# A change to a kernel

A Trainium2 kernel in Tile. Each change is traced through the code before it is run; then its result is given, and at the end why.

## The inputs

From the reference program:

~~~python
kernel_name = 'mk_prb_d1_jaxref_r4_6372e9'
_drawn_inputs = setup_inputs
def setup_inputs(seed: int=0):
    np.random.seed(seed)
    _w = jnp.asarray
    def _L0_attn_setup():
        import jax, jax.numpy as jnp
        import numpy as np
        EMBED_DIM = 256
        NUM_HEADS = 16
        HEAD_DIM = EMBED_DIM // NUM_HEADS
        NUM_FEATS = 64
        YAT_EPS = 0.1
        BATCH = 4
        SEQ = 1024
        def _spherical_features(x, projection):
            x_norm = x / (jnp.linalg.norm(x, axis=-1, keepdims=True) + 1e-08)
            proj = jnp.einsum('bhsd,hfd->bhsf', x_norm, projection)
            return jax.nn.relu(proj) + YAT_EPS
        key = jax.random.key(seed)
        ks = jax.random.split(key, 6)
        s = 1.0 / np.sqrt(EMBED_DIM)
        return {'x': jax.random.normal(ks[0], (BATCH, SEQ, EMBED_DIM), jnp.float32), 'Wq': jax.random.normal(ks[1], (EMBED_DIM, EMBED_DIM), jnp.float32) * s, 'bq': jnp.zeros((EMBED_DIM,), jnp.float32), 'Wk': jax.random.normal(ks[2], (EMBED_DIM, EMBED_DIM), jnp.float32) * s, 'bk': jnp.zeros((EMBED_DIM,), jnp.float32), 'Wv': jax.random.normal(ks[3], (EMBED_DIM, EMBED_DIM), jnp.float32) * s, 'bv': jnp.zeros((EMBED_DIM,), jnp.float32), 'Wo': jax.random.normal(ks[4], (EMBED_DIM, EMBED_DIM), jnp.float32) * s, 'bo': jnp.zeros((EMBED_DIM,), jnp.float32), 'projection': jax.random.normal(ks[5], (NUM_HEADS, NUM_FEATS, HEAD_DIM), jnp.float32)}
    _L0_attn_in = _L0_attn_setup()
    def _L0_ffn_setup():
        import jax, jax.numpy as jnp
        import numpy as np
        NUM_EXPERTS = 8
        TOP_K = 2
        CAP_RATIO = 1.25
        INIT_STD = 0.02
        key = jax.random.key(seed)
        k1, k2, k3, k4 = jax.random.split(key, 4)
        B, T, H, F = (4, 512, 256, 1024)
        x = jax.random.normal(k1, (B, T, H), jnp.float32)
        router_w = jax.random.normal(k2, (NUM_EXPERTS, H), jnp.float32) * INIT_STD
        w1 = jax.random.normal(k3, (NUM_EXPERTS, H, F), jnp.float32) * INIT_STD
        w2 = jax.random.normal(k4, (NUM_EXPERTS, F, H), jnp.float32) * INIT_STD
        return {'x': x, 'router_w': router_w, 'w1': w1, 'w2': w2}
    _L0_ffn_in = _L0_ffn_setup()
    _d = {'L0_attn_x': _L0_attn_in['x'], 'L0_attn_Wq': _L0_attn_in['Wq'], 'L0_attn_bq': _L0_attn_in['bq'], 'L0_attn_Wk': _L0_attn_in['Wk'], 'L0_attn_bk': _L0_attn_in['bk'], 'L0_attn_Wv': _L0_attn_in['Wv'], 'L0_attn_bv': _L0_attn_in['bv'], 'L0_attn_Wo': _L0_attn_in['Wo'], 'L0_attn_bo': _L0_attn_in['bo'], 'L0_attn_projection': _L0_attn_in['projection'], 'L0_ffn_router_w': _L0_ffn_in['router_w'], 'L0_ffn_w1': _L0_ffn_in['w1'], 'L0_ffn_w2': _L0_ffn_in['w2']}
    _x0 = _d['L0_attn_x']
    _d['L0_attn_x'] = jax.random.normal(jax.random.fold_in(jax.random.key(seed), 1), (8, 1024, 256), dtype=_x0.dtype)
    del _x0
    return _d
def setup_inputs(seed=0):
    import zlib
    import numpy as np
    out = dict(_drawn_inputs(seed))
    spreads = {'L0_attn_bq': (0.0, 0.8),
     'L0_attn_bk': (0.0, 0.8),
     'L0_attn_bv': (0.0, 0.1),
     'L0_attn_bo': (0.0, 0.1)}
    factors = {'L0_attn_Wq': 5.889, 'L0_attn_Wk': 5.289, 'L0_attn_Wv': 2.89, 'L0_attn_projection': 8.0}
    for name, (base, spread) in spreads.items():
        noise = np.random.default_rng([zlib.crc32(name.encode()), seed]).standard_normal(out[name].shape)
        drawn = base * np.exp(spread * noise) if base else spread * noise
        out[name] = jnp.asarray(drawn.astype(out[name].dtype))
    for name, factor in factors.items():
        out[name] = (out[name] * factor).astype(out[name].dtype)
    return out
~~~

## The kernel

This version passes the check below.

~~~python
from contextlib import ExitStack
import concourse.bass as bass
import concourse.tile as tile
from concourse.ap import dram_disjoint_views
from concourse import mybir
from concourse.masks import make_identity
from concourse._compat import with_exitstack
F32 = mybir.dt.float32
F32R = mybir.dt.float32r
BF16 = mybir.dt.bfloat16
I32 = mybir.dt.int32
AF = mybir.ActivationFunctionType
ALU = mybir.AluOpType
AX = mybir.AxisListType
P = 128
B, S, D = 8, 1024, 256
NTOK = B * S
H, HD, NF = 16, 16, 64
E, FF = 8, 1024
CAP = int(1.25 * NTOK * 2 / E) + 1
TPE = -(-CAP // P)
SLOTS = TPE * P
TPH = 4
HB = NTOK // (TPH * P)
QKV_N = 3 * D + E
RT = 8
NV1 = 10
NKP = 3
KACT = True
QDVE = False
NFC = FF // P
MBLOCKS = [(0, 4), (4, 4), (8, 4), (12, 4), (16, 4), (20, 1)]
SKEW = 2
@with_exitstack
def kernel_body(
    ctx: ExitStack,
    tc: tile.TileContext,
    x: bass.AP,
    Wq: bass.AP,
    bq: bass.AP,
    Wk: bass.AP,
    bk: bass.AP,
    Wv: bass.AP,
    bv: bass.AP,
    Wo: bass.AP,
    bo: bass.AP,
    proj: bass.AP,
    router_w: bass.AP,
    w1: bass.AP,
    w2: bass.AP,
    out: bass.AP,
):
    nc = tc.nc
    xf = x.rearrange("b s d -> (b s) d")
    dram = ctx.enter_context(tc.tile_pool(name="dram", bufs=1, space=bass.MemoryType.DRAM))
    xn_d = dram.tile([NTOK + P, D], F32, name="xn_d")
    tbl = dram.tile([E * SLOTS, 2], I32, name="tbl")
    const = ctx.enter_context(tc.tile_pool(name="const", bufs=1))
    ident = const.tile([P, P], F32, name="ident")
    make_identity(nc, ident)
    cnt_f = const.tile([P, E], F32, name="cnt_f")
    nc.vector.memset(cnt_f, 0.0)
    def split(dst_hi, dst_lo, src, neg=False, hi_eng=None):
        sc = -1.0 if neg else 1.0
        nc.scalar.mul(dst_hi, src, sc)
        if neg:
            nc.vector.scalar_tensor_tensor(
                dst_lo, src, -1.0, dst_hi.bitcast(F32), ALU.mult, ALU.subtract
            )
        else:
            nc.vector.tensor_tensor(dst_lo, src, dst_hi.bitcast(F32), ALU.subtract)
    with ExitStack() as actx:
        ac = actx.enter_context(tc.tile_pool(name="ac", bufs=1))
        pst = actx.enter_context(tc.tile_pool(name="pst", bufs=2, space=bass.MemoryType.PSUM))
        psm = actx.enter_context(tc.tile_pool(name="psm", bufs=5, space=bass.MemoryType.PSUM))
        pskv = actx.enter_context(tc.tile_pool(name="pskv", bufs=1, space=bass.MemoryType.PSUM))
        nc.scalar.preload_act_table_set("natural_log_exp_and_others")
        tblv = dram_disjoint_views(tbl, 2 * RT)
        whi = ac.tile([P, 2, QKV_N], F32R, name="whi")
        wlo = ac.tile([P, 2, QKV_N], F32R, name="wlo")
        wohi = ac.tile([P, 2, D], F32R, name="wohi")
        wolo = ac.tile([P, 2, D], F32R, name="wolo")
        bbc = ac.tile([P, 2 * D], F32, name="bbc")
        bobc = ac.tile([P, D], F32, name="bobc")
        phi = ac.tile([P, 4, D], F32R, name="phi")
        plo = ac.tile([P, 4, D], F32R, name="plo")
        c01 = ac.tile([P, 1], F32, name="c01")
        nc.vector.memset(c01, 0.1)
        ufull = ac.tile([P, P], BF16, name="ufull")
        nc.vector.memset(ufull, 1.0)
        ustr = ac.tile([P, P], BF16, name="ustr")
        nc.gpsimd.memset(ustr, 0.0)
        nc.gpsimd.affine_select(
            ustr, ustr, pattern=[[-1, P]], compare_op=ALU.is_ge, fill=1.0, base=0, channel_multiplier=1
        )
        wexp = ac.tile([P, RT, E], F32, name="wexp")
        with tc.tile_pool(name="ini", bufs=1) as ini:
            tinit = ini.tile([P, E * TPE, 2], I32, name="tinit")
            nc.gpsimd.memset(tinit, 0)
            nc.gpsimd.iota(tinit[:, :, 0], pattern=[[0, E * TPE]], base=NTOK, channel_multiplier=1)
            nc.sync.dma_start(
                tbl.rearrange("(e p t) c -> p e t c", e=E, p=P),
                tinit.rearrange("p (e t) c -> p e t c", e=E),
            )
            zrow = ini.tile([P, D], F32, name="zrow")
            nc.gpsimd.memset(zrow, 0.0)
            nc.sync.dma_start(xn_d[NTOK : NTOK + P, :], zrow)
            nc.sync.dma_start(out[NTOK : NTOK + P, :], zrow)
            wexp_i = ini.tile([P, RT, E], I32, name="wexp_i")
            nc.gpsimd.iota(wexp_i, pattern=[[0, RT], [-1, E]], base=E, channel_multiplier=0)
            nc.vector.tensor_copy(wexp, wexp_i)
            wst = ini.tile([P, 2, QKV_N], F32, name="wst")
            for i, w in enumerate((Wq, Wk, Wv)):
                nc.scalar.dma_start(wst[:, :, i * D : (i + 1) * D], w.rearrange("(k p) n -> p k n", p=P))
            wost = ini.tile([P, 2, D], F32, name="wost")
            nc.scalar.dma_start(wost, Wo.rearrange("(k p) n -> p k n", p=P))
            for i, bvec in enumerate((bq, bk)):
                nc.scalar.dma_start(bbc[:, i * D : (i + 1) * D], bvec.partition_broadcast(P))
            nc.scalar.dma_start(bobc, bo.partition_broadcast(P))
            rwt = ini.tile([E, D], F32, name="rwt")
            nc.scalar.dma_start(rwt, router_w)
            prs = ini.tile([NF, 4, 2, 64], F32, name="prs")
            for r in range(2):
                for s in range(4):
                    nc.scalar.dma_start(
                        prs[:, s, r, :].rearrange("f (i d) -> f i d", d=HD),
                        proj[4 * s : 4 * s + 4].rearrange("h f d -> f h d"),
                    )
            for k in range(2):
                pt = pst.tile([P, 512], F32, tag="tr", name="ptr")
                nc.tensor.transpose(pt[:, :E], rwt[:, k * P : (k + 1) * P], ident[:E, :E])
                nc.vector.tensor_copy(wst[:, k, 3 * D :], pt[:, :E])
            for k in range(2):
                split(whi[:, k, :], wlo[:, k, :], wst[:, k, :])
            split(wohi, wolo, wost, neg=True)
            bvc = ini.tile([P, 2], F32, name="bvc")
            nc.scalar.dma_start(bvc, bv.rearrange("(k p) -> p k", p=P), allow_slow_non_contiguous=True)
            bvf = ini.tile([P, 2, P], F32, name="bvf")
            nc.vector.tensor_copy(bvf, bvc.unsqueeze(2).to_broadcast([P, 2, P]))
            pbv = psm.tile([P, 512], F32, tag="mm", name="pbv")
            for k in range(2):
                nc.tensor.matmul(pbv[:, :D], bvf[:, k, :], wost[:, k, :], start=k == 0, stop=k == 1)
            nc.vector.tensor_tensor(bobc, bobc, pbv[:, :D], ALU.add)
            msk = ini.tile([P, 4], F32, name="msk")
            mi = ini.tile([P, 4], I32, name="mi")
            nc.gpsimd.iota(mi, pattern=[[0, 4]], base=0, channel_multiplier=1)
            mi2 = ini.tile([P, 4], I32, name="mi2")
            nc.gpsimd.iota(mi2, pattern=[[1, 4]], base=0, channel_multiplier=0)
            nc.vector.tensor_scalar(mi, mi, 63, 4, ALU.bitwise_and, ALU.logical_shift_right)
            nc.vector.tensor_tensor(msk, mi, mi2, ALU.is_equal)
            for s in range(4):
                pt = pst.tile([P, 512], F32, tag="tr", name="ptp")
                nc.tensor.transpose(pt[:, :NF], prs[:, s].rearrange("f r c -> f (r c)"), ident[:NF, :NF])
                pf = ini.tile([P, 4, NF], F32, name="pf", bufs=2)
                nc.vector.tensor_tensor(
                    pf,
                    pt[:, :NF].unsqueeze(1).to_broadcast([P, 4, NF]),
                    msk.unsqueeze(2).to_broadcast([P, 4, NF]),
                    ALU.mult,
                )
                split(
                    phi[:, s, :].rearrange("p (i f) -> p i f", f=NF),
                    plo[:, s, :].rearrange("p (i f) -> p i f", f=NF),
                    pf,
                )
        wk = actx.enter_context(tc.tile_pool(name="wk", bufs=2))
        v1s = [ac.tile([P, H, 32], F32, name=f"v1_{i}") for i in range(NV1)]
        for v1 in v1s:
            nc.gpsimd.memset(v1, 0.0)
            nc.gpsimd.memset(v1[:, :, 16:17], 1.0)
        kps = [ac.tile([P, H, NF + 1], F32, name=f"kp_{i}") for i in range(NKP)]
        for kp in kps:
            nc.gpsimd.memset(kp[:, :, NF : NF + 1], 1.0)
        nums = [ac.tile([P, 8, 32], F32, name=f"num_{i}") for i in range(2)]
        dens = [ac.tile([P, 8, 32], F32, name=f"den_{i}") for i in range(2)]
        for i in range(2):
            nc.gpsimd.memset(nums[i], 0.0)
            nc.gpsimd.memset(dens[i], 0.0)
        def rsqrt(dst, v, n, tag):
            l = wk.tile([P, n], F32, tag=tag + "l", name="rs_l")
            nc.scalar.activation(l, v, AF.Ln)
            r = wk.tile([P, n], F32, tag=tag + "r", name="rs_r")
            nc.scalar.activation(r, l, AF.Exp, scale=-0.5)
            t = wk.tile([P, n], F32, tag=tag + "t", name="rs_t")
            nc.vector.tensor_tensor(t, r, r, ALU.mult)
            nc.vector.scalar_tensor_tensor(t, t, -0.5, v, ALU.mult, ALU.mult)
            nc.vector.scalar_tensor_tensor(dst, t, 1.5, r, ALU.add, ALU.mult)
        qts = {}
        kvp = {}
        nds = {}
        lgs = {}
        qks = {}
        lns = {}
        xns = {}
        def tiles(ap, hb):
            return ap[hb * TPH * P : (hb + 1) * TPH * P, :].rearrange("(t p) d -> p t d", p=P)
        def stage_l(hb):
            xt = wk.tile([P, TPH, D], F32, tag="xt", name="xt")
            nc.sync.dma_start(xt, tiles(xf, hb))
            st = wk.tile([P, TPH, 6], F32, tag="st", name="st")
            mv = wk.tile([P, TPH, 2], F32, tag="mv", name="mv")
            for t in range(TPH):
                nc.vector.bn_stats(st[:, t, :], xt[:, t, :])
                nc.vector.bn_aggr(mv[:, t, :], st[:, t, :])
            ve = wk.tile([P, TPH], F32, tag="ve", name="ve")
            nc.vector.tensor_scalar(ve, mv[:, :, 1], 1e-5, None, ALU.add)
            rstd = wk.tile([P, TPH], F32, tag="rstd", name="rstd", bufs=6)
            rsqrt(rstd, ve, TPH, "ln")
            nmr = wk.tile([P, TPH], F32, tag="nmean", name="nmean", bufs=6)
            nc.vector.scalar_tensor_tensor(nmr, mv[:, :, 0], -1.0, rstd, ALU.mult, ALU.mult)
            lns[hb] = rstd, nmr
            xn = wk.tile([P, TPH, D], F32, tag="xn", name="xn")
            for t in range(TPH):
                nc.scalar.activation(
                    xn[:, t, :], xt[:, t, :], AF.Identity, bias=nmr[:, t : t + 1], scale=rstd[:, t : t + 1]
                )
            nc.sync.dma_start(tiles(xn_d, hb), xn)
            xns[hb] = xn
            yield 1
        def stage_a(hb):
            b, hh = divmod(hb, 2)
            xn = xns.pop(hb)
            qk = wk.tile([P, TPH, 2 * D], F32, tag="qk", name="qk", bufs=3)
            if hh == 0:
                lgs[b] = wk.tile([P, RT, E], F32, tag="lg", name="lg")
            lg = lgs[b]
            ss = wk.tile([P, TPH, 2 * H], F32, tag="ss", name="ss")
            for tp in range(TPH // 2):
                pt = pst.tile([P, 2, 2, P], F32, tag="tr", name="px")
                for k in range(2):
                    for i in range(2):
                        nc.tensor.transpose(pt[:, k, i, :], xn[:, 2 * tp + i, k * P : (k + 1) * P], ident)
                xhi = wk.tile([P, 2, 2, P], F32R, tag="xhi", name="xhi")
                xlo = wk.tile([P, 2, 2, P], F32R, tag="xlo", name="xlo")
                split(xhi, xlo, pt)
                yield 0.4
                for i in range(2):
                    t = 2 * tp + i
                    pqk = psm.tile([P, 512], F32, tag="mm", name="pqk")
                    pv = psm.tile([P, 512], F32, tag="mm", name="pv")
                    n = 0
                    for k in range(2):
                        for a, w in ((xhi, whi), (xhi, wlo), (xlo, whi)):
                            nc.tensor.matmul(pqk, a[:, k, i, :], w[:, k, 0:512], start=n == 0, stop=n == 5)
                            nc.tensor.matmul(pv[:, : D + E], a[:, k, i, :], w[:, k, 512:], start=n == 0, stop=n == 5)
                            n += 1
                        yield 1.0
                    nc.vector.tensor_tensor(qk[:, t, :], pqk, bbc, ALU.add)
                    v1 = v1s[(hb * TPH + t) % NV1]
                    nc.scalar.copy(v1[:, :, 0:HD], pv[:, :D].rearrange("p (h d) -> p h d", d=HD))
                    nc.scalar.copy(lg[:, hh * TPH + t, :], pv[:, D : D + E])
                    sq = wk.tile([P, 512], F32, tag="sq", name="sq")
                    nc.scalar.activation(sq, qk[:, t, :], AF.Square)
                    nc.vector.tensor_reduce(
                        ss[:, t, :], sq.rearrange("p (h d) -> p h d", d=HD), axis=AX.X, op=ALU.add
                    )
            sv = ss.rearrange("p t h -> p (t h)")
            nc.vector.tensor_scalar(sv, sv, 1e-30, None, ALU.max)
            rs = wk.tile([P, TPH * 2 * H], F32, tag="rs", name="rs")
            rsqrt(rs, sv, TPH * 2 * H, "nm")
            nc.vector.tensor_tensor(rs, rs, sv, ALU.mult)
            nc.vector.tensor_scalar(rs, rs, 1e-8, None, ALU.add)
            rn = wk.tile([P, TPH, 2 * H], F32, tag="rn", name="rn")
            nc.vector.reciprocal(rn.rearrange("p t h -> p (t h)"), rs)
            for t in range(TPH):
                q3 = qk[:, t, :].rearrange("p (h d) -> p h d", d=HD)
                nc.gpsimd.tensor_tensor(q3, q3, rn[:, t, :].unsqueeze(2).to_broadcast([P, 2 * H, HD]), ALU.mult)
            qks[hb] = qk
        def stage_r(b):
            lg = lgs.pop(b)
            tok0 = b * RT * P
            N3 = [P, RT, E]
            def w3(name):
                return wk.tile(N3, F32, tag="r_" + name, name="r_" + name)
            def w2t(name):
                return wk.tile([P, RT], F32, tag="r_" + name, name="r_" + name)
            def bc(a):
                return a.unsqueeze(2).to_broadcast(N3)
            def pick(l, m, name):
                nc.vector.tensor_reduce(m, l, axis=AX.X, op=ALU.max)
                s = w3("s" + name)
                nc.vector.tensor_tensor(s, l, bc(m), ALU.is_equal)
                nc.vector.tensor_tensor(s, s, wexp, ALU.mult)
                iw = w2t("iw" + name)
                nc.vector.tensor_reduce(iw, s, axis=AX.X, op=ALU.max)
                oh = w3("oh" + name)
                nc.vector.tensor_tensor(oh, s, bc(iw), ALU.is_equal)
                return iw, oh
            m1, m2 = w2t("m1"), w2t("m2")
            iw1, oh1 = pick(lg, m1, "1")
            yield 1
            l2 = w3("l2")
            nc.vector.scalar_tensor_tensor(l2, oh1, -3.0e38, lg, ALU.mult, ALU.add)
            iw2, oh2 = pick(l2, m2, "2")
            yield 1
            ex = w3("ex")
            nc.vector.tensor_tensor(ex, lg, bc(m1), ALU.subtract)
            nc.scalar.activation(ex, ex, AF.Exp)
            se = w2t("se")
            nc.vector.tensor_reduce(se, ex, axis=AX.X, op=ALU.add)
            nc.vector.reciprocal(se, se)
            nc.vector.tensor_tensor(ex, ex, bc(se), ALU.mult)
            pr = wk.tile([P, 2, RT], F32, tag="r_pr", name="r_pr")
            tmp = w3("tmp")
            for i, oh in enumerate((oh1, oh2)):
                nc.vector.tensor_tensor(tmp, ex, oh, ALU.mult)
                nc.vector.tensor_reduce(pr[:, i, :], tmp, axis=AX.X, op=ALU.add)
            dn = w2t("dn")
            nc.vector.tensor_tensor(dn, pr[:, 0, :], pr[:, 1, :], ALU.add)
            nc.vector.reciprocal(dn, dn)
            ent = wk.tile([P, RT, 2, 2], I32, tag="r_ent", name="r_ent")
            nc.gpsimd.iota(ent[:, :, :, 0], pattern=[[P, RT], [0, 2]], base=tok0, channel_multiplier=1)
            for i in range(2):
                nc.vector.tensor_tensor(ent[:, :, i, 1].bitcast(F32), pr[:, i, :], dn, ALU.mult)
            yield 1
            am = wk.tile(N3, BF16, tag="r_am", name="r_am")
            nc.vector.tensor_tensor(am, oh1, oh2, ALU.add)
            pp = pst.tile([P, 512], F32, tag="tr", name="pp")
            W = (RT + 1) * E
            nc.tensor.matmul(pp[:, : RT * E], ustr, am.rearrange("p t e -> p (t e)"), start=True, stop=False, skip_group_check=True)
            for t in range(RT):
                n = RT - t
                nc.tensor.matmul(
                    pp[:, (t + 1) * E : W].rearrange("p (n e) -> p n e", e=E),
                    ufull,
                    am[:, t : t + 1, :].to_broadcast([P, n, E]),
                    start=False,
                    stop=t == RT - 1,
                    skip_group_check=True,
                )
            yield 1
            rk = w3("rk")
            nc.vector.tensor_tensor(
                rk,
                pp[:, : RT * E].rearrange("p (t e) -> p t e", e=E),
                cnt_f.unsqueeze(1).to_broadcast(N3),
                ALU.add,
            )
            nc.vector.tensor_tensor(cnt_f, cnt_f, pp[:, RT * E : W], ALU.add)
            rr = wk.tile([P, 2, RT], F32, tag="r_rr", name="r_rr")
            for i, oh in enumerate((oh1, oh2)):
                nc.vector.tensor_tensor(tmp, rk, oh, ALU.mult)
                nc.vector.tensor_reduce(rr[:, i, :], tmp, axis=AX.X, op=ALU.add)
            yield 1
            ri = wk.tile([P, 2, RT], I32, tag="r_ri", name="r_ri")
            nc.vector.tensor_copy(ri, rr)
            lo = wk.tile([P, 2, RT], I32, tag="r_lo", name="r_lo")
            nc.vector.tensor_scalar(lo, ri, P - 1, None, ALU.bitwise_and)
            nc.vector.tensor_scalar(ri, ri, 7, None, ALU.logical_shift_right)
            ad = wk.tile([P, 2, RT], F32, tag="r_ad", name="r_ad")
            nc.vector.scalar_tensor_tensor(ad, lo, float(TPE), ri, ALU.mult, ALU.add)
            for i, iw in enumerate((iw1, iw2)):
                nc.vector.scalar_tensor_tensor(ad[:, i, :], iw, -float(SLOTS), ad[:, i, :], ALU.mult, ALU.add)
            nc.vector.tensor_scalar(rr, rr, float(CAP), 65536.0, ALU.is_ge, ALU.mult)
            adr = wk.tile([P, 2, RT], I32, tag="r_adr", name="r_adr")
            nc.vector.scalar_tensor_tensor(adr, ad, float(E * SLOTS), rr, ALU.add, ALU.add)
            yield 1
            for t in range(RT):
                for i in range(2):
                    nc.gpsimd.indirect_dma_start(
                        tblv[2 * t + i][:, :],
                        bass.IndirectOffsetOnAxis(ap=adr[:, i, t : t + 1], axis=0),
                        ent[:, t, i, :],
                        None,
                        bounds_check=E * SLOTS - 1,
                        oob_is_err=False,
                    )
                yield 0.2
        def stage_b(hb):
            b, hh = divmod(hb, 2)
            qk = qks.pop(hb)
            if hh == 0:
                kvp[b] = pskv.tile([P, 4, NF + 1], F32, tag="kv", name="kv")
            kts = []
            qts[hb] = []
            def stacks(c):
                pt = pst.tile([P, TPH, P], F32, tag="tr", name="pqkt")
                for t in range(TPH):
                    nc.tensor.transpose(pt[:, t, :], qk[:, t, c * P : (c + 1) * P], ident)
                for i in range(2):
                    if c < 2:
                        s = wk.tile([P, TPH, P], F32R, tag="qt", name="qt", bufs=12)
                        qts[hb].append(s)
                    else:
                        s = wk.tile([P, TPH, P], F32R, tag="kt", name="kt", bufs=5)
                        kts.append(s)
                    hi, lo = slice(64 * i, 64 * i + 64), slice(64 - 64 * i, 128 - 64 * i)
                    nc.scalar.copy(s[hi], pt[hi])
                    nc.vector.tensor_tensor(s[lo], pt[hi], s[hi].bitcast(F32), ALU.subtract)
            def kv(t):
                v1 = v1s[(hb * TPH + t) % NV1]
                kp = kps[(hb * TPH + t) % NKP]
                tt = hh * TPH + t
                for g in range(4):
                    for j in range(4):
                        h = 2 * (4 * (g // 2) + j) + g % 2
                        nc.tensor.matmul(
                            kvp[b][32 * j : 32 * j + 32, g, :],
                            v1[:, h, :],
                            kp[:, h, :],
                            start=tt == 0 and g == 0,
                            stop=tt == 7 and g == 3,
                            skip_group_check=True,
                        )
            stacks(2)
            yield 0.43
            stacks(3)
            yield 0.43
            for t in range(TPH):
                kp = kps[(hb * TPH + t) % NKP]
                for s2 in range(2):
                    pf = psm.tile([P, 2, D], F32, tag="mm", name="pf")
                    for i in range(2):
                        s = 2 * s2 + i
                        nc.tensor.matmul(pf[:, i, :], kts[s][:, t, :], phi[:, s, :], start=True, stop=False)
                        nc.tensor.matmul(pf[:, i, :], kts[s][:, t, :], plo[:, s, :], start=False, stop=True)
                    dst = kp[:, 8 * s2 : 8 * s2 + 8, 0:NF]
                    src = pf.rearrange("p i (h f) -> p (i h) f", f=NF)
                    if s2 == 0 or KACT:
                        nc.scalar.activation(dst, src, AF.Relu)
                    else:
                        nc.vector.tensor_scalar(dst, src, 0.0, None, ALU.max)
                    yield 0.43
                if t > 0:
                    kv(t - 1)
                    yield 1.03
                if t in (0, 2):
                    stacks(t // 2)
                    yield 0.43
            kv(TPH - 1)
            if hh == 1:
                nds[b] = kv_done(b)
            yield 1.03
        def kv_done(b):
            num, den = nums[b % 2], dens[b % 2]
            kvc = wk.tile([P, 4], F32, tag="kvc", name="kvc")
            nc.vector.tensor_scalar(kvc, kvp[b][:, :, NF], 0.1, None, ALU.mult)
            kvs = wk.tile([P, 4, NF], F32, tag="kvs", name="kvs")
            nc.vector.tensor_tensor(kvs, kvp[b][:, :, 0:NF], kvc.unsqueeze(2).to_broadcast([P, 4, NF]), ALU.add)
            pt = pst.tile([P, 2, 4, 32], F32, tag="tr", name="ptk")
            for g in range(2):
                nc.tensor.transpose(
                    pt[:, g].rearrange("p j m -> p (j m)"),
                    kvs[:, 2 * g : 2 * g + 2, :].rearrange("p g f -> p (g f)"),
                    ident,
                )
            for gg in range(2):
                r = slice(64 * gg, 64 * gg + 64)
                c = slice(16 * gg, 16 * gg + 16)
                for g in range(2):
                    nc.vector.tensor_copy(num[r, 4 * g : 4 * g + 4, c], pt[r, g, :, 0:16])
                    nc.vector.tensor_copy(
                        den[r, 4 * g : 4 * g + 4, c], pt[r, g, :, 16:17].to_broadcast([64, 4, 16])
                    )
            pc = pst.tile([P, 512], F32, tag="tr", name="pc")
            for p in range(8):
                j, c = p % 4, p // 4
                for i, m in enumerate((num, den)):
                    nc.tensor.matmul(
                        pc[32 * j : 32 * j + 32, 2 * c + i : 2 * c + i + 1], m[:, p, :], c01, start=True, stop=True
                    )
            cb = wk.tile([P, 4], F32, tag="cb", name="cb")
            nc.vector.tensor_copy(cb, pc[:, :4])
            return num, den, cb
        def stage_c(hb):
            b, hh = divmod(hb, 2)
            num, den, cb = nds[b]
            xt = wk.tile([P, TPH, D], F32, tag="xs", name="xs")
            nc.sync.dma_start(xt, tiles(xf, hb))
            rstd, nmr = lns.pop(hb)
            sc = wk.tile([P, TPH], F32, tag="sc", name="sc")
            nc.gpsimd.tensor_scalar(sc, rstd, 1.0, None, ALU.add)
            for t in range(TPH):
                nc.scalar.activation(
                    xt[:, t, :], xt[:, t, :], AF.Identity, bias=nmr[:, t : t + 1], scale=sc[:, t : t + 1]
                )
            nc.gpsimd.tensor_tensor(xt, xt, bobc.unsqueeze(1).to_broadcast([P, TPH, D]), ALU.add)
            ohi = wk.tile([P, 2, 512], F32R, tag="ohi", name="ohi", bufs=1)
            olo = wk.tile([P, 2, 512], F32R, tag="olo", name="olo", bufs=1)
            for c in range(2):
                qps = []
                for j in range(4):
                    p = 4 * c + j
                    pf = psm.tile([P, 512], F32, tag="mm", name="pfq")
                    s, q = divmod(p, 2)
                    rhs = qts[hb][s].rearrange("p t n -> p (t n)")
                    nc.tensor.matmul(pf, phi[:, s, q * P : (q + 1) * P], rhs, start=True, stop=False)
                    nc.tensor.matmul(pf, plo[:, s, q * P : (q + 1) * P], rhs, start=False, stop=True)
                    qp = wk.tile([P, 512], F32, tag="qp", name="qp", bufs=6)
                    if j == 3 and QDVE:
                        nc.vector.tensor_scalar(qp, pf, 0.0, None, ALU.max)
                    else:
                        nc.scalar.activation(qp, pf, AF.Relu)
                    qps.append(qp)
                    yield 0.43
                pn = psm.tile([P, 512], F32, tag="mm", name="pn")
                pd = psm.tile([P, 512], F32, tag="mm", name="pd")
                for pso, m in ((pd, den), (pn, num)):
                    for j in range(4):
                        nc.tensor.matmul(
                            pso[32 * j : 32 * j + 32, :], m[:, 4 * c + j, :], qps[j], start=True, stop=True
                        )
                    yield 1.02
                dbias = cb[:, 2 * c + 1 : 2 * c + 2]
                rd = wk.tile([P, 512], F32, tag="rd", name="rd")
                nc.scalar.activation(rd, pd, AF.Ln, bias=dbias)
                nc.scalar.activation(rd, rd, AF.Exp, scale=-1.0)
                dd = wk.tile([P, 512], F32, tag="dd", name="dd")
                nc.vector.scalar_tensor_tensor(dd, pd, dbias, rd, ALU.add, ALU.mult)
                nc.vector.scalar_tensor_tensor(dd, dd, -2.0, rd, ALU.add, ALU.mult)
                nc.vector.scalar_tensor_tensor(dd, pn, cb[:, 2 * c : 2 * c + 1], dd, ALU.add, ALU.mult)
                split(ohi[:, c, :], olo[:, c, :], dd)
            qts.pop(hb)
            for tp in range(2):
                po = psm.tile([P, 2, D], F32, tag="mm", name="po")
                for i in range(2):
                    t = 2 * tp + i
                    n = 0
                    for c in range(2):
                        for a, w in ((ohi, wohi), (ohi, wolo), (olo, wohi)):
                            nc.tensor.matmul(
                                po[:, i, :], a[:, c, t * P : (t + 1) * P], w[:, c, :], start=n == 0, stop=n == 5
                            )
                            n += 1
                ot = wk.tile([P, 2, D], F32, tag="ot", name="ot")
                nc.vector.tensor_tensor(ot, po, xt[:, 2 * tp : 2 * tp + 2, :], ALU.add)
                r0 = (hb * TPH + 2 * tp) * P
                nc.sync.dma_start(out[r0 : r0 + 2 * P, :].rearrange("(t p) d -> p t d", p=P), ot)
                yield 1.3
        COST = {"l": 1, "r": 7.7, "a": 8.8, "b": 9.4, "c": 10.1}
        def interleave(gens):
            live = [[0.0, COST[k], g] for k, g in gens]
            while live:
                live.sort(key=lambda z: z[0] / z[1])
                z = live[0]
                try:
                    z[0] += next(z[2]) + 1e-3
                except StopIteration:
                    live.pop(0)
        for i in range(-3, HB + 2):
            gens = []
            if i + 3 < HB:
                gens.append(("l", stage_l(i + 3)))
            if 0 <= i - 2:
                gens.append(("c", stage_c(i - 2)))
            if 0 <= i < HB:
                gens.append(("b", stage_b(i)))
            if 0 <= i + 2 < HB:
                gens.append(("a", stage_a(i + 2)))
            if 0 <= i and i % 2 == 0 and i < HB:
                gens.append(("r", stage_r(i // 2)))
            interleave(gens)
    moe(ctx, tc, ident, xn_d, tbl, cnt_f, w1, w2, out, split)
def moe(ctx, tc, ident, xn_d, tbl, cnt_f, w1, w2, out, split):
    nc = tc.nc
    mw = ctx.enter_context(tc.tile_pool(name="mw", bufs=2))
    mk = ctx.enter_context(tc.tile_pool(name="mk", bufs=2))
    ps1 = ctx.enter_context(tc.tile_pool(name="ps1", bufs=2, space=bass.MemoryType.PSUM))
    pstr = ctx.enter_context(tc.tile_pool(name="pstr", bufs=2, space=bass.MemoryType.PSUM))
    ps2 = ctx.enter_context(tc.tile_pool(name="ps2", bufs=4, space=bass.MemoryType.PSUM))
    cnt_i = mk.tile([P, E + 1], I32, name="cnt_i", bufs=1)
    cmax = mk.tile([P, 1], F32, name="cmax", bufs=1)
    nc.vector.tensor_copy(cnt_i[:, :E], cnt_f)
    nc.vector.tensor_reduce(cmax, cnt_f, axis=AX.X, op=ALU.max)
    nc.vector.tensor_copy(cnt_i[:, E : E + 1], cmax)
    def load_weights(e):
        w1h = mw.tile([P, 2, FF], F32R, tag="w1h", name="w1h")
        w1l = mw.tile([P, 2, FF], F32R, tag="w1l", name="w1l")
        w2h = mw.tile([P, NFC, D], F32R, tag="w2h", name="w2h")
        w2l = mw.tile([P, NFC, D], F32R, tag="w2l", name="w2l")
        sl = mk.tile([P, TPE, 2], I32, tag="sl", name="sl", bufs=3)
        nc.sync.dma_start(sl, tbl[e * SLOTS : (e + 1) * SLOTS, :].rearrange("(p t) c -> p t c", p=P))
        def part(i):
            k, j = i % 4 // 2, i % 2
            st = mw.tile([P, 512], F32, tag="wst", name="wst", bufs=3)
            if i < 4:
                c = slice(512 * j, 512 * j + 512)
                nc.sync.dma_start(st, w1[e, k * P : (k + 1) * P, c])
                split(w1h[:, k, c], w1l[:, k, c], st)
            else:
                q = 2 * (2 * k + j)
                s3 = st.rearrange("p (c n) -> p c n", n=D)
                nc.sync.dma_start(s3, w2[e, q * P : (q + 2) * P, :].rearrange("(c p) n -> p c n", p=P))
                split(w2h[:, q : q + 2, :], w2l[:, q : q + 2, :], s3)
        return (w1h, w1l, w2h, w2l, sl), part
    def gather(sl, t0, nt):
        xg = mk.tile([P, 4, D], F32, tag="xg", name="xg", bufs=3)
        for t in range(nt):
            nc.gpsimd.indirect_dma_start(
                xg[:, t, :], None, xn_d[:, :], bass.IndirectOffsetOnAxis(ap=sl[:, t0 + t, 0:1], axis=0)
            )
        return xg
    def to_rows(xg, nt):
        N = nt * P
        xh = mk.tile([P, 2, 512], F32R, tag="xh", name="xh")
        xl = mk.tile([P, 2, 512], F32R, tag="xl", name="xl")
        for k in range(2):
            pt = pstr.tile([P, 512], F32, tag="tr", name="pt")
            for t in range(nt):
                nc.tensor.transpose(pt[:, t * P : (t + 1) * P], xg[:, t, k * P : (k + 1) * P], ident)
            split(xh[:, k, :N], xl[:, k, :N], pt[:, :N])
        return xh, xl
    def layer1(wts, x2, N, f):
        w1h, w1l = wts[0], wts[1]
        xh, xl = x2
        ph = ps1.tile([P, 512], F32, tag="h", name="ph")
        n = 0
        for k in range(2):
            for w, a in ((w1h, xh), (w1l, xh), (w1h, xl)):
                nc.tensor.matmul(ph[:, :N], w[:, k, f * P : (f + 1) * P], a[:, k, :N], start=n == 0, stop=n == 5)
                n += 1
        return ph
    def act(ph, N):
        h = mk.tile([P, 512], F32, tag="h", name="h", bufs=3)
        nc.scalar.activation(h[:, :N], ph[:, :N], AF.Silu)
        hh = mk.tile([P, 512], F32R, tag="hh", name="hh", bufs=4)
        hl = mk.tile([P, 512], F32R, tag="hl", name="hl", bufs=4)
        nc.vector.tensor_copy(hh[:, :N], h[:, :N])
        nc.vector.tensor_tensor(hl[:, :N], h[:, :N], hh[:, :N].bitcast(F32), ALU.subtract)
        return hh, hl
    def layer2(wts, py, h2, nt, f):
        w2h, w2l = wts[2], wts[3]
        hh, hl = h2
        for t in range(nt):
            c = slice(t * P, (t + 1) * P)
            o = py[t // 2][:, t % 2, :]
            first = f == 0 and t % 2 == 0
            last = f == NFC - 1 and (t % 2 == 1 or t == nt - 1)
            nc.tensor.matmul(o, hh[:, c], w2h[:, f, :], start=first, stop=False, skip_group_check=True)
            nc.tensor.matmul(o, hh[:, c], w2l[:, f, :], start=False, stop=False, skip_group_check=True)
            nc.tensor.matmul(o, hl[:, c], w2h[:, f, :], start=False, stop=last, skip_group_check=True)
    def combine(sl, py, t0, nt):
        yo = mk.tile([P, 4, D], F32, tag="yo", name="yo")
        for t in range(nt):
            nc.vector.tensor_scalar(
                yo[:, t, :], py[t // 2][:, t % 2, :], sl[:, t0 + t, 1:2].bitcast(F32), None, ALU.mult
            )
        for t in range(nt):
            nc.gpsimd.indirect_dma_start(
                out[:, :],
                bass.IndirectOffsetOnAxis(ap=sl[:, t0 + t, 0:1], axis=0),
                yo[:, t, :],
                None,
                compute_op=ALU.add,
            )
    def new_py(nt):
        return [ps2.tile([P, 2, D], F32, tag="y", name="py") for i in range((nt + 1) // 2)]
    wts, part = load_weights(0)
    for i in range(8):
        part(i)
    blocks = [(e, t0, nt) for e in range(E) for t0, nt in MBLOCKS]
    W = {0: wts}
    parts = {}
    XG = {}
    X = {}
    def prefetch(n):
        if n < len(blocks):
            e, t0, nt = blocks[n]
            XG[n] = gather(W[e][4], t0, nt)
    prefetch(0)
    prefetch(1)
    X[0] = to_rows(XG.pop(0), blocks[0][2])
    hs, pys = {}, {}
    def finish(v):
        n, f = divmod(v, NFC)
        e, t0, nt = blocks[n]
        if f == 0:
            pys[n] = new_py(nt)
        layer2(W[e], pys[n], hs.pop(v), nt, f)
        if f == NFC - 1:
            combine(W[e][4], pys.pop(n), t0, nt)
    for n, (e, t0, nt) in enumerate(blocks):
        if t0 == 0 and e + 1 < E:
            W[e + 1], part = load_weights(e + 1)
            todo = [(part, i) for i in range(8)]
        for f in range(NFC):
            u = n * NFC + f
            if f == 1:
                prefetch(n + 2)
            if f == 4 and n + 1 < len(blocks):
                X[n + 1] = to_rows(XG.pop(n + 1), blocks[n + 1][2])
            if f % 2 == 0 and todo:
                p, i = todo.pop(0)
                p(i)
            hs[u] = act(layer1(W[e], X[n], nt * P, f), nt * P)
            if u >= SKEW:
                finish(u - SKEW)
        X.pop(n)
    for v in range(len(blocks) * NFC - SKEW, len(blocks) * NFC):
        finish(v)
_INS = [
    "L0_attn_x",
    "L0_attn_Wq",
    "L0_attn_bq",
    "L0_attn_Wk",
    "L0_attn_bk",
    "L0_attn_Wv",
    "L0_attn_bv",
    "L0_attn_Wo",
    "L0_attn_bo",
    "L0_attn_projection",
    "L0_ffn_router_w",
    "L0_ffn_w1",
    "L0_ffn_w2",
]
_OUTS = [((NTOK + P, D), "float32")]
def kernel(**inputs):
    import numpy as _np
    import concourse.bacc as _bacc
    import concourse.tile as _tile
    from concourse import mybir as _mybir
    from concourse.bass_utils import run_bass_kernel_spmd as _run
    nc = _bacc.Bacc("TRN2", target_bir_lowering=False, num_devices=1)
    arrays, args = {}, []
    for name in _INS:
        a = _np.ascontiguousarray(inputs[name])
        arrays[f"in_{name}_dram"] = a
        args.append(nc.dram_tensor(f"in_{name}_dram", a.shape, _mybir.dt.from_np(a.dtype), kind="ExternalInput").ap())
    for i, (shape, dtype) in enumerate(_OUTS):
        dt = _mybir.dt.from_np(_np.dtype(dtype))
        args.append(nc.dram_tensor(f"out_{i}_dram", shape, dt, kind="ExternalOutput").ap())
    with _tile.TileContext(nc) as tc:
        kernel_body(tc, *args)
    r = _run(nc, [arrays], core_ids=[0])
    return r.results[0]["out_0_dram"][:NTOK].reshape(B, S, D)
~~~

## The check

Each version is built for the chip and then run in the instruction-level simulator with its race detector on. The run must end, and the outputs must be finite and agree with the reference within bounds. A version can fail by a data race, a semaphore race, a deadlock, NaN or inf, wrong values, a read of memory that it has not written, or a refusal by the build. The simulator fills memory that was never written with NaN and refuses most reads of bytes that still belong to an earlier tile. Tile gives a tile its slot at its first write; tiles of one tag take their slots in the order in which the code first writes them, while other ready work may be reordered; a deadlock over slots is found when the kernel is built.

## Change 1, to the kernel above

~~~diff
--- before.py
+++ after.py
@@ -3,6 +3,7 @@
 import concourse.tile as tile
 from concourse.ap import dram_disjoint_views
 from concourse import mybir
+from concourse.engine_type import EngineType
 from concourse.masks import make_identity
 from concourse._compat import with_exitstack
 F32 = mybir.dt.float32
@@ -29,7 +30,8 @@
 KACT = True
 QDVE = False
 NFC = FF // P
-MBLOCKS = [(0, 4), (4, 4), (8, 4), (12, 4), (16, 4), (20, 1)]
+T1 = 16
+OB = 1
 SKEW = 2
 @with_exitstack
 def kernel_body(
@@ -555,14 +557,16 @@
     nc = tc.nc
     mw = ctx.enter_context(tc.tile_pool(name="mw", bufs=2))
     mk = ctx.enter_context(tc.tile_pool(name="mk", bufs=2))
-    ps1 = ctx.enter_context(tc.tile_pool(name="ps1", bufs=2, space=bass.MemoryType.PSUM))
-    pstr = ctx.enter_context(tc.tile_pool(name="pstr", bufs=2, space=bass.MemoryType.PSUM))
+    ps1 = ctx.enter_context(tc.tile_pool(name="ps1", bufs=3, space=bass.MemoryType.PSUM))
+    pstr = ctx.enter_context(tc.tile_pool(name="pstr", bufs=1, space=bass.MemoryType.PSUM))
     ps2 = ctx.enter_context(tc.tile_pool(name="ps2", bufs=4, space=bass.MemoryType.PSUM))
-    cnt_i = mk.tile([P, E + 1], I32, name="cnt_i", bufs=1)
-    cmax = mk.tile([P, 1], F32, name="cmax", bufs=1)
-    nc.vector.tensor_copy(cnt_i[:, :E], cnt_f)
-    nc.vector.tensor_reduce(cmax, cnt_f, axis=AX.X, op=ALU.max)
-    nc.vector.tensor_copy(cnt_i[:, E : E + 1], cmax)
+    cnt_i = mk.tile([1, 2 * E + 1], I32, name="cnt_i", bufs=1)
+    over = mk.tile([1, 3, E], F32, name="over", bufs=1)
+    for i, lim in enumerate((T1 * P, (T1 + 1) * P)):
+        nc.vector.tensor_scalar(over[:, i, :], cnt_f[0:1, :], float(lim), None, ALU.is_gt)
+    nc.vector.tensor_tensor(over[:, 1, :], over[:, 0, :], over[:, 1, :], ALU.add)
+    nc.vector.tensor_reduce(over[:, 2, 0:1], cnt_f[0:1, :], axis=AX.X, op=ALU.max)
+    nc.vector.tensor_copy(cnt_i, over.rearrange("p a e -> p (a e)")[:, : 2 * E + 1])
     def load_weights(e):
         w1h = mw.tile([P, 2, FF], F32R, tag="w1h", name="w1h")
         w1l = mw.tile([P, 2, FF], F32R, tag="w1l", name="w1l")
@@ -590,16 +594,17 @@
                 xg[:, t, :], None, xn_d[:, :], bass.IndirectOffsetOnAxis(ap=sl[:, t0 + t, 0:1], axis=0)
             )
         return xg
-    def to_rows(xg, nt):
+    def to_rows(xg, nt, k, x2=None):
         N = nt * P
-        xh = mk.tile([P, 2, 512], F32R, tag="xh", name="xh")
-        xl = mk.tile([P, 2, 512], F32R, tag="xl", name="xl")
-        for k in range(2):
-            pt = pstr.tile([P, 512], F32, tag="tr", name="pt")
-            for t in range(nt):
-                nc.tensor.transpose(pt[:, t * P : (t + 1) * P], xg[:, t, k * P : (k + 1) * P], ident)
-            split(xh[:, k, :N], xl[:, k, :N], pt[:, :N])
-        return xh, xl
+        if x2 is None:
+            xh = mk.tile([P, 2, 512], F32R, tag="xh", name="xh")
+            xl = mk.tile([P, 2, 512], F32R, tag="xl", name="xl")
+            x2 = xh, xl
+        pt = pstr.tile([P, 512], F32, tag="tr", name="pt")
+        for t in range(nt):
+            nc.tensor.transpose(pt[:, t * P : (t + 1) * P], xg[:, t, k * P : (k + 1) * P], ident)
+        split(x2[0][:, k, :N], x2[1][:, k, :N], pt[:, :N])
+        return x2
     def layer1(wts, x2, N, f):
         w1h, w1l = wts[0], wts[1]
         xh, xl = x2
@@ -610,11 +615,11 @@
                 nc.tensor.matmul(ph[:, :N], w[:, k, f * P : (f + 1) * P], a[:, k, :N], start=n == 0, stop=n == 5)
                 n += 1
         return ph
-    def act(ph, N):
+    def act(ph, N, tag="", bufs=4):
         h = mk.tile([P, 512], F32, tag="h", name="h", bufs=3)
         nc.scalar.activation(h[:, :N], ph[:, :N], AF.Silu)
-        hh = mk.tile([P, 512], F32R, tag="hh", name="hh", bufs=4)
-        hl = mk.tile([P, 512], F32R, tag="hl", name="hl", bufs=4)
+        hh = mk.tile([P, 512], F32R, tag="hh" + tag, name="hh", bufs=bufs)
+        hl = mk.tile([P, 512], F32R, tag="hl" + tag, name="hl", bufs=bufs)
         nc.vector.tensor_copy(hh[:, :N], h[:, :N])
         nc.vector.tensor_tensor(hl[:, :N], h[:, :N], hh[:, :N].bitcast(F32), ALU.subtract)
         return hh, hl
@@ -645,49 +650,129 @@
             )
     def new_py(nt):
         return [ps2.tile([P, 2, D], F32, tag="y", name="py") for i in range((nt + 1) // 2)]
-    wts, part = load_weights(0)
-    for i in range(8):
-        part(i)
-    blocks = [(e, t0, nt) for e in range(E) for t0, nt in MBLOCKS]
-    W = {0: wts}
-    parts = {}
-    XG = {}
-    X = {}
+    def weights_now(e):
+        w, part = load_weights(e)
+        for i in range(8):
+            part(i)
+        return w
+    def over_rows(e):
+        xg = gather(W[e][4], T1, 2)
+        pt = pstr.tile([P, 2, 2 * P], F32, tag="tr", name="pto")
+        for k in range(2):
+            for t in range(2):
+                nc.tensor.transpose(pt[:, k, t * P : (t + 1) * P], xg[:, t, k * P : (k + 1) * P], ident)
+        xh = mk.tile([P, 2, 2 * P], F32R, tag="xoh", name="xoh", bufs=1)
+        xl = mk.tile([P, 2, 2 * P], F32R, tag="xol", name="xol", bufs=1)
+        split(xh, xl, pt)
+        return xh, xl
+    def over1(e, x2, i):
+        xh, xl = x2
+        w1h, w1l = W[e][0], W[e][1]
+        phs = [ps1.tile([P, 2, 2 * P], F32, tag="h", name="pho") for _ in range(OB)]
+        for arm in tc.Switch({EngineType.PE: any_over[e]}, n=2):
+            if arm == 1:
+                for b in range(OB):
+                    for j in range(2):
+                        f = 2 * (OB * i + b) + j
+                        n = 0
+                        for k in range(2):
+                            for w, a in ((w1h, xh), (w1l, xh), (w1h, xl)):
+                                nc.tensor.matmul(
+                                    phs[b][:, j, :],
+                                    w[:, k, f * P : (f + 1) * P],
+                                    a[:, k, :],
+                                    start=n == 0,
+                                    stop=n == 5,
+                                )
+                                n += 1
+        return [act(ph.rearrange("p j n -> p (j n)"), 512, "o", 4) for ph in phs]
+    def over2(e, h2s):
+        w2h, w2l = W[e][2], W[e][3]
+        py = ps2.tile([P, 2, D], F32, tag="y", name="pyo")
+        for arm in tc.Switch({EngineType.PE: n_over[e]}, n=3):
+            for f in range(NFC if arm else 0):
+                hh, hl = h2s[f // 2]
+                for t in range(arm):
+                    c = slice((f % 2 * 2 + t) * P, (f % 2 * 2 + t + 1) * P)
+                    for n, (a, w) in enumerate(((hh, w2h), (hh, w2l), (hl, w2h))):
+                        nc.tensor.matmul(
+                            py[:, t, :],
+                            a[:, c],
+                            w[:, f, :],
+                            start=f == 0 and t == 0 and n == 0,
+                            stop=f == NFC - 1 and t == arm - 1 and n == 2,
+                            skip_group_check=True,
+                        )
+        combine(W[e][4], [py], T1, 2)
+    any_over, n_over = [], []
+    for e in range(E):
+        any_over.append(nc.tensor.value_load(cnt_i[0:1, e : e + 1], min_val=0, max_val=1))
+        n_over.append(nc.tensor.value_load(cnt_i[0:1, E + e : E + e + 1], min_val=0, max_val=2))
+    W = {0: weights_now(0)}
+    blocks = [(e, t0) for e in range(E) for t0 in range(0, T1, 4)]
+    XG, X = {}, {}
     def prefetch(n):
         if n < len(blocks):
-            e, t0, nt = blocks[n]
-            XG[n] = gather(W[e][4], t0, nt)
+            e, t0 = blocks[n]
+            XG[n] = gather(W[e][4], t0, 4)
     prefetch(0)
     prefetch(1)
-    X[0] = to_rows(XG.pop(0), blocks[0][2])
+    X[0] = to_rows(XG[0], 4, 0)
+    to_rows(XG[0], 4, 1, X[0])
     hs, pys = {}, {}
     def finish(v):
         n, f = divmod(v, NFC)
-        e, t0, nt = blocks[n]
+        e, t0 = blocks[n]
         if f == 0:
-            pys[n] = new_py(nt)
-        layer2(W[e], pys[n], hs.pop(v), nt, f)
+            pys[n] = new_py(4)
+        layer2(W[e], pys[n], hs.pop(v), 4, f)
         if f == NFC - 1:
-            combine(W[e][4], pys.pop(n), t0, nt)
-    for n, (e, t0, nt) in enumerate(blocks):
-        if t0 == 0 and e + 1 < E:
+            combine(W[e][4], pys.pop(n), t0, 4)
+    ho, xo = {}, {}
+    for n, (e, t0) in enumerate(blocks):
+        first, last = t0 == 0, t0 == T1 - 4
+        if first and e + 1 < E:
             W[e + 1], part = load_weights(e + 1)
             todo = [(part, i) for i in range(8)]
         for f in range(NFC):
             u = n * NFC + f
             if f == 1:
                 prefetch(n + 2)
-            if f == 4 and n + 1 < len(blocks):
-                X[n + 1] = to_rows(XG.pop(n + 1), blocks[n + 1][2])
+            if last and f == 2:
+                xo[e] = over_rows(e)
+            if n + 1 < len(blocks):
+                if f == 3:
+                    X[n + 1] = to_rows(XG[n + 1], 4, 0)
+                if f == 5:
+                    to_rows(XG[n + 1], 4, 1, X[n + 1])
             if f % 2 == 0 and todo:
                 p, i = todo.pop(0)
                 p(i)
-            hs[u] = act(layer1(W[e], X[n], nt * P, f), nt * P)
+            hs[u] = act(layer1(W[e], X[n], 4 * P, f), 4 * P)
             if u >= SKEW:
                 finish(u - SKEW)
-        X.pop(n)
-    for v in range(len(blocks) * NFC - SKEW, len(blocks) * NFC):
+            if first and e > 0 and f < 4 // OB:
+                ho.setdefault(e - 1, []).extend(over1(e - 1, xo[e - 1], f))
+            if first and e > 0 and f == 4 // OB + 1:
+                over2(e - 1, ho.pop(e - 1))
+    n = len(blocks) * NFC
+    for v in range(n - SKEW, n):
         finish(v)
+    for i in range(4 // OB):
+        ho.setdefault(E - 1, []).extend(over1(E - 1, xo[E - 1], i))
+    over2(E - 1, ho.pop(E - 1))
+    most = nc.values_load(cnt_i[0:1, 2 * E : 2 * E + 1], min_val=0, max_val=NTOK)
+    with tc.If(most > (T1 + 2) * P):
+        nt = TPE - T1 - 2
+        for e in range(E):
+            w = weights_now(e)
+            xg = gather(w[4], T1 + 2, nt)
+            x2 = to_rows(xg, nt, 0)
+            to_rows(xg, nt, 1, x2)
+            py = new_py(nt)
+            for f in range(NFC):
+                layer2(w, py, act(layer1(w, x2, nt * P, f), nt * P), nt, f)
+            combine(w[4], py, T1 + 2, nt)
 _INS = [
     "L0_attn_x",
     "L0_attn_Wq",
~~~

### Trace

1. Hunks in order.
- Import of `EngineType`; `MBLOCKS` gives way to `T1 = 16`, `OB = 1`.
- PSUM pools: `ps1` 2 to 3, `pstr` 2 to 1, `ps2` stays 4.
- `cnt_i` becomes [1, 17]; `over` [1, 3, 8] holds two flags per expert and the maximum.
- `to_rows` does one `k` per call; `act` takes a tag suffix and a buffer count.
- New `over_rows`, `over1`, `over2`: tags `xoh`, `xol`, `hho`, `hlo`, plus extra tiles on `h`, `y`, `tr`, `xg`, `yo`.
- Sixteen PE `value_load`s; main blocks are four per expert; overflow work of e-1 runs in the first block of e; a tail `tc.If` covers tiles 18 to 20.

2. PSUM space. 3 + 1 + 4 = 8 banks of 2 KiB. `pho` [P, 2, 256] and `pyo` [P, 2, 256] in fp32 are each one bank, and so is `pto`. The Trainium skill's PSUM page gives 8 banks per partition, so the sum is exactly full and fits.

3. The counts. `cnt_f` holds the same counts on every partition, since `ufull` is all ones. `over[:, 0]` = cnt > 2048, `over[:, 1]` = cnt > 2176, then their sum, which is 0, 1 or 2. `over[:, 2, 0:1]` is the maximum. The copy takes flat elements 0..16: two rows of 8 and element 16, which is `over[0, 2, 0]`. All 17 are written before the copy. The registers read columns e, 8+e and 16. The ranges 0..1 and 0..2 hold.

4. Does the slot table give the right tiles? Rank r goes to lo*21 + (r >> 7), so tile index t is r >> 7. Main blocks take t 0..15, ranks below 2048. `over_rows` takes t 16 and 17. The tail takes `nt` = 21 - 16 - 2 = 3, t 18..20, when the maximum exceeds 2304. Coverage is complete up to TPE = 21.

5. Block pipeline: 32 blocks. At n = 0, f = 1 gathers block 2; f = 3 and f = 5 transpose block 1. `xg` has 3 slots. At n = 3 (last, e = 0) f = 1 gathers block 5, f = 2 gathers the overflow of e = 0, and block 4 is held until f = 5: three live tiles. Block 6's gather at n = 4, f = 1 finds a slot free by then. At n = 31, `n + 1 < len(blocks)` stops the transposes, and `over_rows(7)` still runs. `xh` is written per k before `layer1` reads it at the next block.

6. Is the single `tr` bank a cycle? `pt`, then `pto`, then `pt` are each filled by PE, drained by `split`, and the drain needs only `xh` or `xoh` slots. `xoh` (one slot) is last read by `over1(e-1, .., 3)` in block 4e; it is written again at block 4e+3. No cycle there.

7. Weight slots. At n = 8 (e = 2), `load_weights(3)` makes tiles, and at f = 0 `p(i)` writes `w1h` of expert 3. With two slots, that one belongs to expert 1, yet `over1(1, xo[1], 0..3)` still reads `W[1][0]` later in the code. So the write of `w1h(3)` must be scheduled after four Switch units that follow it in the code. The blocked instructions are `split`'s writes; `over1` needs `xoh(1)`, `W[1]` and a `ps1` slot, none of which depends on `w1h(3)`. The `wst` tag has 3 slots for parts 0, 1, 2, and part 3 at f = 6 waits too, holding nothing that `over1` wants. Since other ready work may be reordered, this drains. `w2h(1)` is last read by `over2` at f = 5, while part 4 comes in the next block. `sl` has three slots for e-1, e, e+1. Whether a Switch unit is schedulable ahead of an earlier blocked write is not printed; a residual deadlock risk remains.

8. `hho` and `hlo`: four tiles from i = 0..3, all read by `over2` at f = 5. `h2s[f // 2]` uses indices 0..3; column (f % 2 * 2 + t)*128 matches [j, token] with 256 tokens per j. f = 2*i + j in `over1` covers 0..7. Correct.

9. Accumulation in `over1`: each j group finishes six matmuls before the next `start`, which clears bits but not data. In `over2`, only f = 0, t = 0, n = 0 has `start`; t = 1 finds clear bits and overwrites at first, then adds. Correct values for arm 2.

10. What happens in arm 0 of `over1`? The matmuls stand under `if arm == 1:`. With any_over = 0 nothing writes `phs[0]`. After the Switch, unconditionally, `act(ph.rearrange("p j n -> p (j n)"), 512, "o", 4)` makes ScalarE read all 512 columns. The bank last held a main `ph` or another `pho`. No memset or other writer of `pho` exists.

11. Is arm 0 ever taken? The counts sum to 8192*2 = 16384 over 8 experts, an average of exactly 2048. Unless all eight equal 2048, some expert is below it; if all equal 2048, the test `is_gt` is false for all. So at least one expert takes arm 0, on every input.

12. Would the stale data alter results? Old sums are finite, Silu keeps them finite, and `over2` arm 0 does not use them. `combine(W[e][4], [py], T1, 2)` then multiplies stale `py` by the slot weights. Slots 16 and 17 are unfilled, so `tinit` gives weight 0 and row NTOK+p: it adds 0 to rows outside the returned ones. In arm 1, `py[:, 1, :]` is likewise unwritten and multiplied by 0. Numerically the design is harmless.

13. Does the check tolerate it? It refuses most reads of bytes that still belong to an earlier tile. In arm 0 the `pho` bytes were last written under another tile, and `pyo` likewise in arm 0 and its upper half in arm 1. The multiplication by zero comes after the read, so it does not excuse it. The writers at build time exist in arm 1 or 2, so the build can find a first write and a slot; the lack shows only when the branch runs. No printed line closes this.

14. Engines: the Switch names PE only, and its arms hold only matmuls. `most` is loaded for all engines by `values_load`, and the tail body uses several. The tail repeats weights on two slots with no carried tile. Operands in PSUM are read by ScalarE and VectorE only. The stale reads are ordered after earlier PE work by Tile, so no race is visible.

15. Weighing. The arm-0 read of `pho`, followed by that of `pyo`, is certain for at least one expert and conflicts with the rule on stale bytes. A slot deadlock around the Switch is possible and would come earlier, at build. Values look right if the simulator does not follow ownership through the branch. The forecast is a refused read of another tile's PSUM data.

Verdict before the run: it reads memory that it has not written, or goes out of bounds (chance of passing: 38 in 100).

### Result

The version read memory that it had not written, or went out of bounds.

~~~text
RuntimeError: Attempt to read data for psum tensor pho_9588 (id: 668) accessed memory that's potentially conflicting with
  - ph_9503 (line 611, id: 665)
~~~

## Trying a fix

Steps 10, 11 and 13 found this fault: `pho_9588` is read by `act` after an arm 0 that wrote nothing, and its bytes still belong to `ph_9503` from `layer1`. Both `pho` and `pyo` need an unconditional write before their `tc.Switch`.

~~~diff
--- before.py
+++ after.py
@@ -670,4 +670,6 @@
         w1h, w1l = W[e][0], W[e][1]
         phs = [ps1.tile([P, 2, 2 * P], F32, tag="h", name="pho") for _ in range(OB)]
+        for ph in phs:
+            nc.vector.memset(ph, 0.0)
         for arm in tc.Switch({EngineType.PE: any_over[e]}, n=2):
             if arm == 1:
@@ -690,4 +692,5 @@
         w2h, w2l = W[e][2], W[e][3]
         py = ps2.tile([P, 2, D], F32, tag="y", name="pyo")
+        nc.vector.memset(py, 0.0)
         for arm in tc.Switch({EngineType.PE: n_over[e]}, n=3):
             for f in range(NFC if arm else 0):
~~~

Each memset claims its whole bank before the Switch, so every later read finds bytes of its own tile. Arm 0 yields zeros, and arm 1 of `over2` leaves zeros in the upper half. The first matmul with `start` still clears the written-bits, so sums stay right. No tile or bank is added. The risk left is VectorE now waiting for an `h` or `y` slot ahead of the PE arms, and faults in the branch synchronisation that the refused read hid. Chance of passing: 86 in 100.

The patched version passed the check.

The run confirms that a write of `pho` and `pyo` ahead of each Switch removes the refused read; it tested neither `memset` alone, and the patched version was not run on a chip. The patch cures the fault, but makes the PE arms wait for VectorE even where the matmuls overwrite the whole bank. So "need an unconditional write" is too strict: by the rule, PE matmuls of zeros in the arms that leave bytes unwritten should also do.

## Why change 1 failed

The rule that decides the case is the check's own, printed above the change: most reads of bytes that still belong to an earlier tile are refused, whatever the value is used for later.

Before the change no runtime branch stood between write and read. `layer1` wrote `ph[:, :N]` and `act` read the same columns; `layer2` and `combine` both covered `t` below `nt`.

By the code a chip would likely be unharmed: arm 0 of `over2` ignores the activations, and stale finite `pyo` is multiplied by weight 0 and added to rows from `NTOK` on, which are cut off.

The trace in hindsight. The forecast was right. Step 10 decided it, by finding the read that stands outside the Switch; step 11 showed that arm 0 is taken on every input, and step 13 that the multiplication by zero comes too late. The slot deadlock left open in step 7 did not occur: the failing version had already reached the simulator, and the patched version passed. Step 13's doubt is settled too: the build accepted a tile written in one arm only, and the branch was caught at run time. The unwritten `pyo` named in steps 12 and 13 was never reported, since the run stopped earlier; the patched version writes it as well, so no run shows it alone.

To carry over. When a change puts a tile's writes into the arms of a runtime branch and its read outside, check that on every arm each byte the read covers has been written before the read, even where the value is later multiplied by zero.
